# A change to a kernel

A Trainium2 kernel in raw Bass. Each change is traced through the code before it is run; then its result is given, and at the end why.

## The inputs

From the reference program:

~~~python
kernel_name = 'mk_xattn_ffn_d4_seqx_r4_b75f92'
~~~

The reference program's inputs, by name, type and shape:

~~~text
x: float32 [4, 512, 256]
ctx_1024: float32 [4, 1601, 256]
L0_xattn_wq_w: float32 [256, 256]
L0_xattn_wk_w: float32 [256, 256]
L0_xattn_wv_w: float32 [256, 256]
L0_xattn_dense_w: float32 [256, 256]
L0_xattn_wq_b: float32 [256]
L0_xattn_wk_b: float32 [256]
L0_xattn_wv_b: float32 [256]
L0_xattn_dense_b: float32 [256]
L0_ffn_Wg: float32 [256, 8]
L0_ffn_We: float32 [8, 256, 256]
L0_ffn_be: float32 [8, 256]
L1_xattn_Wq: float32 [256, 256]
L1_xattn_bq: float32 [256]
L1_xattn_Wk: float32 [256, 256]
L1_xattn_bk: float32 [256]
L1_xattn_Wv: float32 [256, 256]
L1_xattn_bv: float32 [256]
L1_xattn_Wo: float32 [256, 256]
L1_xattn_bo: float32 [256]
L1_ffn_W_router: float32 [256, 4]
L1_ffn_W1: float32 [4, 256, 1024]
L1_ffn_b1: float32 [4, 1024]
L1_ffn_Wo: float32 [1024, 256]
L1_ffn_bo: float32 [256]
L1_ffn_ln_gamma: float32 [256]
L1_ffn_ln_beta: float32 [256]
L2_xattn_Wq: float32 [256, 256]
L2_xattn_Wk: float32 [256, 256]
L2_xattn_Wv: float32 [256, 256]
L2_xattn_Wo: float32 [256, 256]
L2_ffn_w_shared_in: float32 [256, 512]
L2_ffn_w_shared_out: float32 [256, 256]
L2_ffn_w1_shared: float32 [256, 512]
L2_ffn_w2: float32 [8, 256, 256]
L2_ffn_w_gate: float32 [256, 8]
L2_ffn_gate_bias: float32 [8]
L3_xattn_Wq: float32 [256, 256]
L3_xattn_bq: float32 [256]
L3_xattn_Wk: float32 [256, 256]
L3_xattn_bk: float32 [256]
L3_xattn_Wv: float32 [256, 256]
L3_xattn_bv: float32 [256]
L3_xattn_Wo: float32 [256, 256]
L3_xattn_bo: float32 [256]
L3_ffn_W1: float32 [256, 128]
L3_ffn_b1: float32 [128]
L3_ffn_W2: float32 [128, 16]
L3_ffn_b2: float32 [16]
L3_ffn_Wg1: float32 [256, 128]
L3_ffn_bg1: float32 [128]
L3_ffn_Wg2: float32 [128, 1]
L3_ffn_bg2: float32 [1]
L3_ffn_expert_scales: float32 [16, 256]
L3_ffn_expert_biases: float32 [16, 256]
~~~

## The kernel

This version passes the check below. Parts that the changes do not touch are left out, as marked.

~~~python
from collections import Counter
from contextlib import ExitStack
import numpy as np
import concourse.bass as bass
from concourse import mybir
F32 = mybir.dt.float32
F32R = mybir.dt.float32r
BF16 = mybir.dt.bfloat16
I32 = mybir.dt.int32
U32 = mybir.dt.uint32
ALU = mybir.AluOpType
ACT = mybir.ActivationFunctionType
AX = mybir.AxisListType
P = 128
BATCH, SEQ, DM = 4, 512, 256
# ... lines 16 to 19 left out
KC = DM // P
# ... lines 21 to 23 left out
GROUPS = HEADS // GROUP
UNITS = BATCH * GROUPS
KEY_CHUNKS = [(k, min(P, CTX - k)) for k in range(0, CTX, P)]
KEY_BLOCKS = [(k, min(BANK, CTX - k)) for k in range(0, CTX, BANK)]
# ... lines 28 to 46 left out
FC = SEQ // P
# ... lines 48 to 60 left out
        self.sem, self.n = sem, 0
# ... lines 62 to 83 left out
    def sem(self, name):
        if name not in self.sems:
            self.sems[name] = self.top.enter_context(self.nc.semaphore(name))
        return self.sems[name]
    def sbuf(self, scope, name, shape, dt=F32):
        self.names += 1
        return scope.enter_context(self.nc.sbuf_tensor(f"{name}_{self.names}", shape, dt))
# ... lines 91 to 102 left out
    def at(self, step, j=0):
        return self.visit[step + (("bank", j),)]
    def filled(self, k):
        return self.sem(f"filled{k}")
# ... lines 107 to 114 left out
def spread(steps, begin, end):
    return [(begin + (i + 0.5) * (end - begin) / len(steps), step) for i, step in enumerate(steps)]
def in_order(placed):
    return [step for _, _, step in sorted((place, n, step) for n, (place, step) in enumerate(placed)) if step[0] != "idle"]
# ... lines 119 to 124 left out
def mm(e, dst, pairs, tile_position=None):
    for i, (lhsT, rhs) in enumerate(pairs):
        if tile_position is None:
            last = e.matmul(dst, lhsT, rhs, start=i == 0, stop=i == len(pairs) - 1)
        else:
            last = e.matmul(dst, lhsT, rhs, start=i == 0, stop=i == len(pairs) - 1, tile_position=tile_position)
    return last
def mm3(e, dst, items):
# ... lines 133 to 135 left out
    return mm(e, dst, passes)
# ... lines 137 to 142 left out
def x_final(c, f, b):
    if f < 0:
        return c.sem(f"x_in{b}"), 16
    if f == 3:
        return c.sem("f1_added"), c.nth["f1_add", f, b]
    if f == 7:
        return c.sem("f3_added"), c.nth["f3_row", f, 4 * b + 3]
    last = {0: ("proj", f, b, 3), 1: ("f0_biases", f, 4 * b + 3), 2: ("l1_proj", f, b, 2), 4: ("proj", f, b, 3),
            5: ("f2_routed", f, 4 * b + 3, E2 // 2 - 1), 6: ("proj", f, b, 3)}[f]
    k, v = c.at(last)
    return c.drained(k), v
# ... lines 154 to 166 left out
class Norm:
    def __init__(self, c):
        self.c = c
    def steps(self, f, b):
        return [("n_stats", f, b, i) for i in range(4)] + [
            ("n_power", f, b), ("n_root", f, b), ("n_rows", f, b, 0), ("n_rows", f, b, 2), ("idle",),
            ("n_turn", f, b, 0), ("n_turn", f, b, 2)]
# ... lines 174 to 205 left out
    def vector(self, e, step):
# ... lines 207 to 211 left out
        if kind == "n_stats":
            i = step[3]
            if i == 0:
                e.wait_ge(*x_final(c, f - 1, b))
# ... lines 216 to 251 left out
class Attention:
    def __init__(self, c, norm, f, tag, softmax, biased, after=None):
        self.c, self.norm, self.f, self.tag, self.softmax, self.biased, self.after = c, norm, f, tag, softmax, biased, after
# ... lines 255 to 267 left out
    def work(self, sc, mine):
# ... lines 269 to 284 left out
        if self.after:
            self.after.share(self)
# ... lines 287 to 291 left out
    def value_steps(self, b, begin, end):
        return [("values", self.f, b, i) for i in range(begin, end)]
    def cycle_steps(self, u, i):
# ... lines 295 to 299 left out
        steps = []
# ... lines 301 to 311 left out
        if self.softmax and u + 1 < UNITS:
# ... lines 313 to 317 left out
    def cycle_maxima(self, u, i):
# ... lines 319 to 321 left out
        return self.max_steps(ahead)[first:first + (5 if i < 6 else 2)] if ahead < UNITS else []
    def slot_steps(self, u, i):
        f, (b, g) = self.f, divmod(u, GROUPS)
        keys = [self.key_steps(b + 1, cc) for cc in range(KC)]
        steps = [("turn_acc", f, u - 1)] if self.softmax and u and i == 2 else []
# ... lines 327 to 331 left out
        elif g == 1:
            if i < 2 and b:
                steps += [("proj", f, b - 1, t) for t in (2 * i, 2 * i + 1)]
            if i >= 3 and b + 1 < BATCH:
                steps += [self.query_steps(b + 1)[0:1], self.query_steps(b + 1)[1:2], keys[0][0:1], keys[0][1:2]][i - 3]
        elif g == 2 and i < 4 and b + 1 < BATCH:
            steps += [keys[0][2:4], keys[1][0:1], keys[1][1:2], keys[1][2:4]][i]
        elif g == 3 and i > 1 and b + 1 < BATCH:
            steps += self.value_steps(b + 1, *((0, 1), (1, 3), (3, 4), (4, 6), (6, 7))[i - 2])
        others = {(0, 5): ("ctx", f, b + 1), (2, 1): ("half", f, 4 * b + 4, 0), (2, 4): ("half", f, 4 * b + 4, 1)}
        if (g, i) in others and b + 1 < BATCH:
            steps.append(others[g, i])
        return steps
    def behind_maxima(self, step):
        return self.softmax and step[2:4] >= (UNITS - 2, 10)
    def max_steps(self, u):
        return [("max", self.f, u, p, qt, i) for p in range(HALVES) for qt in range(SEQ // P) for i in range(MAX_SPLIT)]
    def plan(self, mine):
        c, f, softmax = self.c, self.f, self.softmax
        self.acc = 3 if softmax else 6
        if softmax:
            scores = misc = turns = first_values = Ring(0, 1, 2)
            maxima, prelude, tail = Ring(4, 6), Ring(4, 5, 6, 7), Ring(0, 1, 2, 4, 5, 6, 7)
        else:
            scores, misc, turns, first_values = Ring(0, 2, 4), Ring(7), Ring(0, 1, 2), Ring(7, 3)
            maxima, prelude = None, Ring(3, 4, 5, 7)
        ring, placed = {}, []
        def put(steps, begin, end, banks=None):
            ring.update(dict.fromkeys(steps, banks))
            placed.extend(spread(steps, begin, end))
        if 0 in mine:
            put(self.norm.steps(f, 0)[:8], -3.7, -3.6)
            put(self.norm.steps(f, 0)[9:], -2.45, -2.4, turns)
        for b in mine:
            if b:
                put(self.norm.steps(f, b), GROUPS * (b - 1) + 0.05, GROUPS * (b - 1) + 0.9, misc)
        put(self.key_steps(0, 0), -3.5, -2.5, prelude)
        put(self.query_steps(0)[:1], -2.35, -2.3, prelude)
        put([("half", f, 0, 0)], -2.28, -2.28)
        put(self.query_steps(0)[1:], -2.25, -2.2, prelude)
        put(self.key_steps(0, 1), -2, -1.6, prelude)
        put([("half", f, 0, 1)], -1.25, -1.25)
        for i, step in enumerate(self.value_steps(0, 0, 7)):
            at = -1.5 + 0.5 * (i // 3) + 0.01 * (i % 3)
            put([step], at, at, first_values)
        put([("warm", f)], -0.29, -0.29)
        if softmax:
            put([("ones", f, 1)], -1.5, -1.5)
            put([("ones", f, 2)], -1.1, -1.1)
            put(self.max_steps(0) + [("max_close", f, 0)], -1.2, -0.2, maxima)
            put(self.max_steps(1)[:2], -0.2, -0.15, maxima)
            put([("max_turn", f, 0)], -0.14, -0.14, misc)
            put(self.max_steps(1)[2:7], -0.13, 0, maxima)
        put([("unit", f, 1)], -1.1, -1.1)
        if self.biased:
            put([("fold", f)], -0.22, -0.22, misc)
        for u in range(UNITS):
            steps = [step for i in range(7) for step in self.cycle_steps(u, i)]
            put(steps, u, u + 1, misc)
# ... lines 391 to 394 left out
            if u + 2 < UNITS and (u + 2) % GROUPS:
                put([("unit", f, u + 2)], u + 0.02, u + 0.02)
        for b in range(BATCH):
            first = b * GROUPS
            if self.biased:
# ... lines 400 to 408 stand in the diff
        if softmax:
            put([("turn_acc", f, UNITS - 1)] + [("turn_ctx", f, BATCH - 1, t0) for t0 in (0, 2)], UNITS + 0.1, UNITS + 0.2, misc)
        put([("proj", f, BATCH - 1, t) for t in range(4)], UNITS + 0.3, UNITS + 0.4, misc)
        self.order = in_order(placed)
        one_bank = ("keys", "query", "values", "proj", "fold", "turn_acc", "turn_ctx", "max", "max_turn", "n_turn", "scores")
        one_bank += self.after.BANKED if self.after else ()
        self.exp_n, self.split_n, self.beside, seconds, last_max, n = {}, {}, {}, set(), {}, 0
        for step in self.order:
# ... lines 417 to 429 left out
            if kind in ("keys", "query"):
                kind = "early" if self.early(step) else "late"
                c.count[kind] += 1
                self.split_n[step] = c.count[kind]
    def load(self, e, first):
# ... lines 435 to 443 left out
        if first:
            for b in range(1, BATCH):
# ... lines 446 to 461 left out
    def load_context(self, e, b):
        c = self.c
        src = c.I["ctxT"][:, b, :].rearrange("(k p) s -> p k s", p=P)
        for n, (k0, kn) in enumerate(KEY_BLOCKS):
            e.dma_start(self.ctxT[:, :, k0:k0 + kn], src[:, :, k0:k0 + kn]).then_inc(c.sem(f"ctx_in{n}"), 16)
# ... lines 467 to 470 left out
    def unit_in(self, u, p):
        b, g = divmod(u, GROUPS)
        if g == 0:
            return self.c.sem(f"half_in{p}"), 16 * LOADS * (BATCH * self.past + b + 1)
        of_slot = [v for v in range(UNITS) if v % GROUPS and v % 3 == u % 3]
# ... lines 476 to 484 left out
    def tensor(self, e):
        c, f, softmax, norm = self.c, self.f, self.softmax, self.norm
        rows = STACK if softmax else PART_ROWS
        for step in self.order:
# ... lines 489 to 494 left out
            if kind == "keys":
                _, _, b, cc, n = step
                k0, kn = KEY_BLOCKS[n]
                if b == cc == n == 0:
                    self.wait_key_weights(e)
                if cc == 0:
                    e.wait_ge(c.sem(f"ctx_in{n}"), 16 * (BATCH * self.past + b + 1))
                mm(e, bank[:, 0:kn], [(self.wk[:, q, cc * P:(cc + 1) * P], self.ctxT[:, q, k0:k0 + kn])
                                      for q in range(KC)]).then_inc(c.filled(k), 1)
            elif kind == "query":
# ... lines 505 to 509 left out
                mm(e, bank, [(self.wq[:, q, cc * P:(cc + 1) * P], c.hT[:, q, rows_of(b)])
                             for q in range(KC)]).then_inc(c.filled(k), 1)
            elif kind == "values":
# ... lines 513 to 515 left out
                for n in range(len(KEY_BLOCKS) if i == 0 else 0):
                    e.wait_ge(c.sem(f"ctx_in{n}"), 16 * (BATCH * self.past + b + 1))
                k0, kn = KEY_CHUNKS[i]
                mm(e, bank[0:kn, 0:DM], [(self.ctxT[:, q, k0:k0 + kn], self.wv[:, q, :])
                                         for q in range(KC)]).then_inc(c.filled(k), 1)
            elif kind == "max":
# ... lines 522 to 528 left out
                for j in range(2):
                    at = slice(64 * j, 64 * j + PART_ROWS)
                    t = mm(e, c.bank(k + j)[:, 0:MAX_WIDTH], [(self.qst[u % 3][at, p, qt * P:(qt + 1) * P],
# ... lines 532 to 538 left out
            elif kind == "scores":
                _, _, u, kc, h0 = step
                k0, kn = KEY_CHUNKS[kc]
# ... lines 542 to 551 left out
                for h in range(h0, h0 + self.wide):
                    at = slice(64 * (h % 2), 64 * (h % 2) + rows)
                    t = mm(e, c.bank(k + h - h0)[0:kn, :], [(self.kst[u % 3][at, h // 2, k0:k0 + kn],
# ... lines 555 to 574 left out
            elif kind == "fold":
                e.wait_ge(c.sem("bv_spread"), c.nth[step])
                mm(e, bank[:, 0:DM], [(self.accs[:, q * P:(q + 1) * P], self.wo[:, q, :]) for q in range(KC)]).then_inc(c.filled(k), 1)
# ... lines 578 to 583 left out
            elif kind == "turn_ctx":
                _, _, b, t0 = step
                k0, v0 = c.at(("turn_acc", f, 4 * b + 3))
                e.wait_ge(c.drained(k0), v0)
                for j in range(2):
                    for q in range(KC):
                        at = (KC * j + q) * P
                        t = e.transpose(bank[:, at:at + P], self.crow[:, t0 + j, q * P:(q + 1) * P], c.ident[:, :])
                t.then_inc(c.filled(k), 1)
            elif kind == "proj":
                _, _, b, t = step
                if softmax:
                    k0, v0 = c.at(("turn_ctx", f, b, t - t % 2))
                    e.wait_ge(c.drained(k0), v0)
                elif t == 0:
                    e.wait_ge(c.sem("evacuated"), c.nth["evacuate", f, 4 * b + 3])
                left = self.cT if softmax else self.ctxn[b % 2]
                mm(e, bank[:, 0:DM], [(left[:, g, t * P:(t + 1) * P], self.wo[:, g, :])
                                      for g in range(left.shape[1])]).then_inc(c.filled(k), 1)
            elif self.after and self.after.owns(step):
                self.after.tensor_step(e, step)
            else:
                norm.tensor(e, step)
    def scalar(self, e):
        c, f, softmax, norm = self.c, self.f, self.softmax, self.norm
        for step in self.order:
            kind = step[0]
            if kind in ("keys", "query"):
                (k, v), (raw, hi, bias) = c.at(step), self.split_of(step)
                if not (softmax or self.early(step)):
# ... lines 614 to 622 left out
                if self.early(step):
# ... lines 624 to 659 left out
            elif kind == "turn_ctx":
                _, _, b, t0 = step
                k, v = c.at(step)
                if b and t0 == 0:
                    k0, v0 = c.at(("proj", f, b - 1, 3))
                    e.wait_ge(c.filled(k0), v0)
                e.wait_ge(c.filled(k), v)
                src = c.bank(k).rearrange("p (t q n) -> p q t n", q=KC, n=P)
                e.activation(self.cT[:, :, t0 * P:(t0 + 2) * P].rearrange("p q (t n) -> p q t n", n=P), src,
# ... lines 669 to 681 left out
        _, _, b, i = step
# ... lines 683 to 686 left out
        _, _, b, i = step
# ... lines 688 to 691 left out
    def split_of(self, step):
        if step[0] == "keys":
            _, _, b, cc, n = step
            k0, kn = KEY_BLOCKS[n]
# ... lines 696 to 700 left out
    def early(self, step):
# ... lines 702 to 709 left out
    def vector(self, e):
        c, f, softmax, norm = self.c, self.f, self.softmax, self.norm
        e.memset(c.bank(self.acc), 0.0).then_inc(c.sem("acc_zeroed"), 1)
        for step in self.order:
# ... lines 714 to 770 left out
            elif kind == "turn_acc":
# ... lines 772 to 774 left out
                if b and g == 0:
                    k0, v0 = c.at(("turn_ctx", f, b - 1, 2))
                    e.wait_ge(c.filled(k0), v0)
# ... lines 778 to 787 left out
            elif kind == "proj":
# ... lines 789 to 793 left out
                else:
                    e.wait_ge(*x_final(c, f - 1, b))
# ... lines 796 to 802 left out
        c, f, softmax, norm = self.c, self.f, self.softmax, self.norm
# ... lines 804 to 841 left out
    def wait_place(self, e, u):
        if u >= 3:
            e.wait_ge(*self.last_scores(u - 3))
        elif self.softmax:
            e.wait_ge(self.c.sem(f"ones{u}"), (0, 6).index(self.f) + 1)
# ... lines 847 to 887 left out
class Gates:
# ... lines 889 to 913 left out
    def vector(self, e, step):
# ... lines 915 to 942 left out
        elif kind == "g_hot":
            e.wait_ge(*self.last[g])
            e.wait_ge(c.sem(f"iota_made{self.f}"), 1)
            for i, o in enumerate(self.hot):
# ... lines 947 to 952 left out
    def weigh(self, e, g, weight):
        c, ts = self.c, tiles_of(g)
        e.wait_ge(*self.last[g])
        for i, o in enumerate(self.hot):
# ... lines 957 to 960 left out
    def logits(self, e, step, norm, w):
        c, _, g = self.c, *step[1:]
# ... lines 963 to 967 left out
        for i in range(4):
            t = 4 * g + i
            last = mm(e, c.bank(k)[:, i * n:(i + 1) * n], [(c.hT[:, q, t * P:(t + 1) * P], w[:, q, :]) for q in range(KC)])
# ... lines 971 to 981 left out
        self.c, self.f, self.norm = c, f, norm
# ... lines 983 to 998 left out
class FeedForward0:
    def __init__(self, c, norm, f):
        self.c, self.norm, self.f = c, norm, f
# ... lines 1002 to 1014 left out
    def work(self, sc, mine):
# ... lines 1016 to 1020 left out
        ring, placed = Ring(*range(8)), [(-0.14, ("f0_we", f))]
        for g in range(BATCH):
            ready = self.norm.steps(f, g) if g in mine else []
            ready += [("logits", f, g), ("h_split", f, g)] + self.gates.softmax_steps(g) + self.gates.largest_steps(g)
            ready += [("f0_shares", f, g), ("f0_weigh", f, g), ("idle",), ("f0_turn", f, g)]
# ... lines 1026 to 1028 left out
            placed += spread(ready, g - 0.9, g - 0.15) + spread(main, g, g + 1)
            if g + 1 < BATCH:
                placed += spread(self.norm.steps(f + 1, g)[:6], g + 1.1, g + 1.9)
        self.order = in_order(placed)
        for step in self.order:
            c.number(step, ring if step[0] in ("logits", "f0_turn", "f0_experts", "f0_biases", "n_turn") else None)
    def tensor(self, e):
        c, f, gates = self.c, self.f, self.gates
        for step in self.order:
# ... lines 1038 to 1057 left out
            elif kind == "f0_biases":
                t = step[2]
                k, v = c.at(step)
                if t % 4 == 0:
                    k0, v0 = c.at(("f0_turn", f, t // 4))
                    e.wait_ge(c.drained(k0), v0)
                if v > 1:
                    e.wait_ge(c.drained(k), v - 1)
                mm(e, c.bank(k)[:, 0:DM], [(self.dT[:, t * P:(t + 1) * P], self.be[:, :])]).then_inc(c.filled(k), 1)
# ... lines 1067 to 1071 left out
    def scalar(self, e):
        c, f = self.c, self.f
        for step in self.order:
# ... lines 1075 to 1097 left out
    def vector(self, e):
        c, f, gates, norm = self.c, self.f, self.gates, self.norm
        for step in self.order:
# ... lines 1101 to 1150 left out
    def gpsimd(self, e):
        self.gates.make_iota(e)
        for step in self.order:
# ... lines 1154 to 1161 left out
class Autocorrelation:
# ... lines 1163 to 1165 left out
        self.c, self.norm, self.f = c, norm, f
    def place(self, sc):
# ... lines 1168 to 1171 left out
        self.fwd, self.inv = c.sbuf(sc, "fwd", [P, FC, SEQ]), c.sbuf(sc, "inv", [P, FC, SEQ])
# ... lines 1173 to 1176 left out
    def load(self, e, first):
# ... lines 1178 to 1181 left out
        load_weight(e, self.inv, I["idft"], w_in)
# ... lines 1183 to 1186 left out
    def wait_weights(self, e):
        e.wait_ge(self.c.sem("l1_weights_in"), 160)
    def work(self, sc, mine):
        c, f, half = self.c, self.f, self.HALF
        self.ctx = [c.sbuf(sc, "ctx", [P, KC, SEQ]) for _ in range(BATCH)]
# ... lines 1192 to 1200 stand in the diff
            return [c.sbuf(sc, name, shape, dt) for _ in range(2)]
        self.corr, self.kern = both("corr", [half, SEQ]), both("kern", [half, SEQ])
        self.top8, self.idx, self.idxf = both("top8", [half, 8]), both("idx", [half, 8], U32), both("idxf", [half, 8])
        self.neg, self.tot, self.wts = both("neg", [half, 1]), both("tot", [half, 1]), both("wts", [half, 8])
        self.kernT = both("kernT", [P, FC, half])
# ... lines 1206 to 1228 stand in the diff
        for step in self.order:
            c.number(step, ring if step[0] in banked else None)
    def spectrum_steps(self, name, b):
        return [("l1_spec", self.f, name, b, f0) for f0 in (0, 2)]
    def columns(self, n):
# ... lines 1234 to 1240 left out
    def tensor(self, e):
        c, f, half = self.c, self.f, self.HALF
        for step in self.order:
            kind = step[0]
            if kind in ("l1_crow", "l1_dft", "l1_spec", "l1_corr", "l1_kturn", "l1_kspec", "l1_time", "l1_proj"):
# ... lines 1246 to 1249 left out
            if kind == "l1_crow":
                _, _, b, t0 = step
                e.wait_ge(c.sem(f"l1_ctx_in{b}"), 16)
                for j in range(2):
                    for q in range(KC):
                        at = (KC * j + q) * P
                        t = e.transpose(bank[:, at:at + P], self.ctx[b][:, q, (t0 + j) * P:(t0 + j + 1) * P], c.ident[:, :])
                t.then_inc(c.filled(k), 1)
            elif kind == "l1_dft":
# ... lines 1259 to 1261 left out
                if src == "h":
                    e.wait_ge(c.sem("l1_rows_made"), c.nth["l1_rows", f, b])
                else:
                    for t0 in (0, 2):
                        e.wait_ge(*self.made(("l1_crow", f, b, t0)))
                rows = (self.hrows if src == "h" else self.crows)[b % 2]
                mm(e, bank, [(rows[:, q, i * P:(i + 1) * P], self.fwd[:, q, :]) for q in range(FC)]).then_inc(c.filled(k), 1)
            elif kind == "l1_spec":
# ... lines 1270 to 1273 left out
                for j in range(2):
                    at = (f0 + j) * P
                    t = mm(e, bank[:, j * DM:(j + 1) * DM], [(src[:, q, at:at + P], self.w[name][:, q, :]) for q in range(KC)])
                t.then_inc(c.filled(k), 1)
            elif kind == "l1_corr":
# ... lines 1279 to 1281 left out
                mm(e, bank[0:half, :], [(re[:, 0, at], self.inv[:, 0, :]), (re[:, 1, at], self.inv[:, 1, :]),
                                        (im[:, 0, at], self.inv[:, 2, :]), (im[:, 1, at], self.inv[:, 3, :])]).then_inc(c.filled(k), 1)
            elif kind == "l1_kturn":
                n = step[2]
                e.wait_ge(c.sem("l1_kern"), n + 1)
                for q in range(FC):
                    t = e.transpose(bank[:, q * half:(q + 1) * half], self.kern[n][:, q * P:(q + 1) * P], c.ident[0:half, 0:half])
                t.then_inc(c.filled(k), 1)
            elif kind == "l1_kspec":
                n = step[2]
                e.wait_ge(*self.made(("l1_kturn", f, n)))
                for j in range(FC):
                    t = mm(e, bank[:, j * half:(j + 1) * half], [(self.fwd[:, q, j * P:(j + 1) * P], self.kernT[n][:, q, :])
                                                                 for q in range(FC)])
                t.then_inc(c.filled(k), 1)
# ... lines 1297 to 1303 stand in the diff
                for i in range(KC):
                    e.wait_ge(*self.made(("l1_time", f, b, i)))
                for j in range(2):
                    q0 = (t0 + j) * P
                    t = mm(e, bank[:, j * DM:(j + 1) * DM], [(self.turned[b % 2][:, q, q0:q0 + P], self.w["o"][:, q, :])
                                                             for q in range(KC)])
# ... lines 1310 to 1312 left out
    def spectrum(self, name, b):
        return self.vf[b] if name == "v" else self.freq["qk".index(name)]
    def scalar(self, e):
        c, f = self.c, self.f
        for step in self.order:
            kind = step[0]
            if kind == "l1_crow":
                _, _, b, t0 = step
# ... lines 1321 to 1324 left out
                e.activation(self.crows[b % 2][:, t0:t0 + 2, :].rearrange("p t d -> p (t d)"), c.bank(k),
# ... lines 1326 to 1347 left out
            elif kind == "l1_kturn":
# ... lines 1349 to 1351 left out
                e.activation(self.kernT[n][:, :, :].rearrange("p t n -> p (t n)"), c.bank(k)[:, 0:FC * self.HALF],
                             ACT.Copy).then_inc(c.drained(k), 1)
            elif kind == "l1_time":
                _, _, b, i = step
                k, v = c.at(step)
                e.wait_ge(*self.seen(("l1_proj", f, b - 2, 2) if b >= 2 else ("l1_spec", f, "q", b + 2, 2)))
# ... lines 1358 to 1361 left out
    def vector(self, e):
        c, f = self.c, self.f
        for step in self.order:
            kind = step[0]
            if kind == "l1_rows":
# ... lines 1367 to 1386 left out
            elif kind == "l1_prod":
# ... lines 1388 to 1408 left out
            elif kind == "l1_kspec":
                at = self.columns(step[2])
                k, v = c.at(step)
                view = c.bank(k)[:, 0:FC * self.HALF].rearrange("p (f n) -> p f n", n=self.HALF)
# ... lines 1413 to 1420 left out
            elif kind == "l1_out":
                self.delay(e, step)
            elif kind == "l1_proj":
                _, _, b, t0 = step
                k, v = c.at(step)
                rows = c.x[:, 4 * b + t0:4 * b + t0 + 2, :].rearrange("p t d -> p (t d)")
                e.wait_ge(c.sem("l1_biased"), c.nth["l1_bias", f, b])
# ... lines 1428 to 1431 left out
    def correlate(self, e, b):
# ... lines 1433 to 1437 left out
        for i, (qo, ko) in enumerate(self.PRODUCTS):
            p = self.prod[i % 2]
            if i >= 2:
                e.wait_ge(c.dve.sem, read[i - 2])
            elif b:
                e.wait_ge(c.sem("l1_crossed"), b)
            t = e.tensor_tensor(p[:, :, :], self.freq[0][:, qo:qo + 2, :], self.freq[1][:, ko:ko + 2, :], ALU.mult)
# ... lines 1445 to 1454 left out
            else:
                t.then_inc(c.sem("l1_crossed"), 1)
    def cross_spectrum(self, e, n):
        c, at = self.c, self.columns(n)
        re, qiki, im, qikr = (t[:, :, at] for t in self.cross)
        re0, qiki0, im0, hold = self.cross[0][0:1, 0, at], self.cross[1][0:1, 0, at], self.cross[2][0:1, 0, at], self.hold[:, at]
        e.wait_ge(c.sem("l1_crossed"), 2 * n + 2)
# ... lines 1462 to 1487 left out
        self.last = c.dve.count(e.tensor_scalar(wts[:, 0:TOP], wts[:, 0:TOP], tot[:, 0:1], None, ALU.mult))
    def delay(self, e, step):
        c, (_, f, b, i) = self.c, step
        e.wait_ge(c.sem("l1_delays"), b // 2 + 1)
        for f0 in (0, 2):
# ... lines 1493 to 1503 stand in the diff
                per_head = by[:, i, b * HEADS:(b + 1) * HEADS].unsqueeze(2).to_broadcast([P, HEADS, DH])
                a = c.dve.count(e.tensor_tensor(p[:, n, :].rearrange("p (h d) -> p h d", d=DH),
                                                vf[:, v, :].rearrange("p (h d) -> p h d", d=DH), per_head, ALU.mult))
            e.wait_ge(c.dve.sem, a)
            s = e.tensor_tensor(o[:, row, :], p1[:, n, :], p2[:, n, :], op)
        s.then_inc(c.sem("l1_out_made"), 1)
    def gpsimd(self, e):
# ... lines 1511 to 1514 left out
        for step in self.order:
            if step[0] == "l1_bias":
# ... lines 1517 to 1519 left out
                e.wait_ge(c.sem("l1_rows_made"), c.nth["l1_rows", f, b])
# ... lines 1521 to 1524 left out
    def sync(self, e):
        c = self.c
        for b in range(BATCH):
            e.dma_start(self.ctx[b][:, :, :],
                        c.I["ctxT"][:, b, 0:SEQ].rearrange("(k p) s -> p k s", p=P)).then_inc(c.sem(f"l1_ctx_in{b}"), 16)
class FeedForward1:
    PIECES = 1 + IC
    def __init__(self, c, norm, f):
        self.c, self.norm, self.f = c, norm, f
# ... lines 1534 to 1562 left out
    def work(self, sc, mine):
# ... lines 1564 to 1577 left out
        placed = [((-0.45, -0.4, 0.01)[n] if n < 3 else 0.09 * (n - 2), ("f1_piece", f, n)) for n in range(self.PIECES)]
        for g in range(BATCH):
            ready = self.norm.steps(f, g) if g in mine else []
            ready += [("logits", f, g)] + self.gates.largest_steps(g) + [("idle",), ("f1_turn", f, g), ("f1_half", f, g)]
            placed += spread(ready, g - 0.95, g - 0.35)
            placed += spread([("f1_expert", f, g, ex) for ex in range(E1)], g - 0.25, g - 0.2)
            placed += spread([("f1_first", f, g, i) for i in range(IC)], g, g + 0.75)
            placed += spread([("f1_second", f, g, i) for i in range(4)], g + 0.8, g + 1)
            placed.append((g + 0.4, ("f1_residual", f, g)))
            placed += spread([("f1_power", f, g), ("f1_root", f, g), ("f1_scale", f, g), ("idle",), ("f1_add", f, g)],
                             g + 1.05, g + 1.25)
            if g + 1 < BATCH:
                placed += spread(self.norm.steps(f + 1, g), g + 1.3, g + 1.7)
        self.order = in_order(placed)
        ring = Ring(*range(8))
        banked = ("logits", "f1_turn", "f1_expert", "f1_first", "f1_second", "n_turn")
        for step in self.order:
# ... lines 1595 to 1601 left out
    def tensor(self, e):
        c, f, gates = self.c, self.f, self.gates
        for step in self.order:
# ... lines 1605 to 1616 left out
            elif kind == "f1_expert":
# ... lines 1618 to 1620 left out
                mm(e, bank, [(self.pickb[:, ex, :], self.hotb[g % 2][:, :])]).then_inc(c.filled(k), 1)
            elif kind == "f1_first":
# ... lines 1623 to 1628 left out
                for ex in range(E1):
                    if i == 0:
                        for j, pair in enumerate(passes):
# ... lines 1632 to 1637 left out
                for j, pair in enumerate(passes):
                    t = e.matmul(bank, *pair, start=i > 0 and j == 0, stop=j == len(passes) - 1)
                t.then_inc(c.filled(k), 1)
            elif kind == "f1_second":
# ... lines 1642 to 1644 left out
                mm(e, bank[:, 0:DM], [(self.inner[:, j, i * P:(i + 1) * P], self.wo[:, j, :])
# ... lines 1646 to 1648 left out
    def scalar(self, e):
        c, f = self.c, self.f
        for step in self.order:
# ... lines 1652 to 1682 left out
    def vector(self, e):
        c, f, gates, norm = self.c, self.f, self.gates, self.norm
        low = c.dve.count(e.memset(gates.v[:, :, :], -3.4e38))
        for step in self.order:
# ... lines 1687 to 1725 left out
            elif kind == "f1_residual":
# ... lines 1727 to 1729 left out
                e.wait_ge(*x_final(c, f - 1, g))
# ... lines 1731 to 1821 left out
class FeedForward2:
    def __init__(self, c, norm, f):
        self.c, self.norm, self.f = c, norm, f
# ... lines 1825 to 1842 left out
    def work(self, sc, mine):
# ... lines 1844 to 1850 left out
        self.parts = [(name, k, slice(None)) for name in ("wsi", "w1", "wso") for k in range(KC)]
        self.parts += [("w2", k, slice(at, at + 2)) for k in range(KC) for at in range(0, E2, 2)]
        ring, placed = Ring(*range(8)), [(-0.14, ("f2_split", f))]
        for g in range(BATCH):
# ... lines 1855 to 1860 left out
            placed += spread(ready, g - 0.9, g - 0.15) + spread(main, g, g + 1)
            if g + 1 < BATCH:
                placed += spread(self.norm.steps(f + 1, g), g + 1.1, g + 1.9)
        self.order = in_order(placed)
        banked = ("logits", "f2_hidden", "f2_shared", "f2_routed", "n_turn")
        for step in self.order:
# ... lines 1867 to 1876 left out
    def tensor(self, e):
        c, f, gates = self.c, self.f, self.gates
        for step in self.order:
# ... lines 1880 to 1914 left out
    def scalar(self, e):
        c, f = self.c, self.f
        for step in self.order:
            kind = step[0]
            if kind == "f2_split":
                e.wait_ge(c.sem("f2_hidden_in"), 32)
                for name, q, part in self.parts:
# ... lines 1922 to 1926 left out
            elif kind == "f2_hidden":
# ... lines 1928 to 1934 left out
                if g >= 2:
                    k0, v0 = c.at(("f2_routed", f, 4 * (g - 2) + 3, E2 // 2 - 1))
                    e.wait_ge(c.filled(k0), v0)
# ... lines 1938 to 1942 left out
    def split_lo(self, e, k, sem):
        for n, (name, q, part) in enumerate(self.parts):
# ... lines 1945 to 1949 left out
    def vector(self, e):
        c, f, gates, norm = self.c, self.f, self.gates, self.norm
        for step in self.order:
# ... lines 1953 to 1972 left out
            elif kind == "f2_shared":
                t = step[2]
                k, v = c.at(step)
                if t % 4 == 0:
                    e.wait_ge(*x_final(c, f - 1, t // 4))
# ... lines 1978 to 2000 left out
    def gpsimd(self, e):
        c, f = self.c, self.f
        self.gates.make_iota(e)
        for step in self.order:
# ... lines 2005 to 2019 left out
class FeedForward3:
# ... lines 2021 to 2023 left out
        self.c, self.norm, self.f, self.rows_normed = c, norm, f, {}
    def place(self, sc):
# ... lines 2026 to 2033 left out
        self.places = c.sbuf(sc, "places", [P, self.STACKED])
# ... lines 2035 to 2045 left out
        for at in (0, self.LOW):
# ... lines 2047 to 2050 left out
    def prepare(self, e):
        c, low = self.c, self.LOW
        self.gates.make_iota(e)
        a = c.pool.count(e.memset(self.places[:, :], -1.0))
        e.wait_ge(c.sem(f"iota_made{self.f}"), 1)
        e.wait_ge(c.pool.sem, a)
        e.tensor_copy(self.places[:, 0:E3], self.gates.iota[:, :])
        e.tensor_copy(self.places[:, low:low + E3], self.gates.iota[:, :]).then_inc(c.sem("f3_places"), 1)
# ... lines 2059 to 2067 left out
    def batch_steps(self, g):
        f = self.f
        ready = [("f3_hidden", f, g, 0), ("f3_hidden", f, g, 1), ("f3_scores", f, g, 0), ("f3_scores", f, g, 1),
                 ("f3_rows", f, g)] + self.gates.softmax_steps(g) + self.gates.largest_steps(g)[:2]
        return ready + [("f3_hot", f, g), ("idle",), ("f3_turn", f, g), ("idle",)] + [("f3_row", f, t) for t in range(4 * g, 4 * g + 4)]
    def share(self, attention):
        place, rows, hot = attention.ctxT[:, :, :].rearrange("p k s -> p (k s)"), 4 * DM, 4 * self.STACKED
        self.left = ("values", attention.f, BATCH - 1, LAST_KC)
        self.loaded = attention.unit_in(UNITS - 1, 0)
        self.early = [place[:, i * SEQ:(i + 1) * SEQ] for i in range(2)] + [
            attention.qp.hi[0:self.STACKED, 0, :], place[:, 2 * SEQ:2 * SEQ + rows].rearrange("p (t d) -> p t d", d=DM),
            place[:, 2 * SEQ + rows:2 * SEQ + rows + hot].rearrange("p (t e) -> p t e", t=4)]
    def work(self, sc, mine):
        c, f = self.c, self.f
# ... lines 2082 to 2099 stand in the diff
    def tensor_step(self, e, step):
        c, f, gates, kind = self.c, self.f, self.gates, step[0]
        if kind in ("f3_hidden", "f3_scores", "f3_row"):
            k, v = c.at(step)
            if v > 1:
                e.wait_ge(c.drained(k), v - 1)
        if kind == "f3_hidden":
# ... lines 2107 to 2112 left out
            mm(e, c.bank(k), [(w[:, q, :], c.hT[:, q, rows_of(g)]) for q in range(KC)]).then_inc(c.filled(k), 1)
        elif kind == "f3_scores":
            _, _, g, j = step
            k0, v0 = c.at(("f3_hidden", f, g, j))
            e.wait_ge(c.drained(k0), v0)
            src, w, n = self.buffers(g)[j], (self.w2, self.wg2)[j], (E3, 1)[j]
            for i in range(4):
                t = mm(e, c.bank(k)[:, i * n:(i + 1) * n], [(src[:, i * P:(i + 1) * P], w[:, 0, :])])
            t.then_inc(c.filled(k), 1)
        elif kind == "f3_turn":
# ... lines 2123 to 2129 left out
        elif kind == "f3_row":
            t = step[2]
            k0, v0 = c.at(("f3_turn", f, t // 4))
            e.wait_ge(c.drained(k0), v0)
            if t == 0:
                e.wait_ge(c.sem("f3_split"), 1)
            mm(e, c.bank(k), [(self.buffers(t // 4)[2][:, t % 4 * P:(t % 4 + 1) * P], self.scale_bias[:, :])]).then_inc(c.filled(k), 1)
    def tensor(self, e):
        for step in self.order:
            self.tensor_step(e, step) if self.owns(step) else self.norm.tensor(e, step)
    def scalar_step(self, e, step):
        c, f, kind = self.c, self.f, step[0]
        if kind == "f3_hidden":
            _, _, g, j = step
            k, v = c.at(step)
            if g == j == 0:
# ... lines 2146 to 2152 stand in the diff
        elif kind == "f3_scores" and step[3] == 1:
            k, v = c.at(step)
            e.wait_ge(c.filled(k), v)
            e.activation(self.gate[:, tiles_of(step[2])], c.bank(k)[:, 0:4], ACT.Exp, scale=-1.0,
                         bias=self.minus_bg2[:, 0:1]).then_inc(c.drained(k), 1)
        elif kind == "f3_turn":
            g = step[2]
# ... lines 2160 to 2168 stand in the diff
            self.gates.scalar(e, step)
    def scalar(self, e):
        for step in self.order:
            self.scalar_step(e, step) if self.owns(step) else self.norm.scalar(e, step)
    def vector_step(self, e, step):
        c, f, gates, kind = self.c, self.f, self.gates, step[0]
        if kind == "f3_scores":
# ... lines 2176 to 2185 left out
            else:
                k0, v0 = c.at(("f3_scores", f, g, 0))
                e.wait_ge(c.drained(k), v)
                a = c.dve.count(e.tensor_scalar(gate, gate, 1.0, None, ALU.add))
                e.wait_ge(c.dve.sem, a)
                a = c.dve.count(e.reciprocal(gate, gate))
                e.wait_ge(c.drained(k0), v0)
                e.wait_ge(c.dve.sem, a)
                a = c.dve.count(e.tensor_tensor(rows, rows, over(gate, E3), ALU.mult))
# ... lines 2195 to 2205 stand in the diff
                a = c.dve.count(e.tensor_scalar(self.buffers(g)[3][:, i, :], c.x[:, t, :], c.meanvar[:, t, 0:1],
                                                c.rstd[:, t:t + 1], ALU.subtract, ALU.mult))
            self.rows_normed[g] = a
        elif kind == "f3_hot":
# ... lines 2210 to 2218 stand in the diff
            t = step[2]
            k, v = c.at(step)
            h = self.buffers(t // 4)[3][:, t % 4, :]
            e.wait_ge(c.dve.sem, self.rows_normed[t // 4])
            e.wait_ge(c.filled(k), v)
# ... lines 2224 to 2227 left out
    def vector(self, e):
        for step in self.order:
            self.vector_step(e, step) if self.owns(step) else self.norm.vector(e, step)
    def gpsimd_step(self, e, step):
        if step[0] == "f3_row":
# ... lines 2233 to 2236 left out
    def gpsimd(self, e):
        for step in self.order:
# ... lines 2239 to 2241 left out
class Phases:
    ENGINES = ("tensor", "vector", "scalar", "gpsimd")
    def __init__(self, c):
        self.c, norm = c, Norm(c)
# ... lines 2246 to 2248 left out
        self.all.append(self.all[6].after)
    def place(self):
        for chain in CHAINS:
            scopes = {f: ExitStack() for f in chain}
            for f in chain[::-1]:
                self.all[f].place(scopes[f])
            for f in chain:
                with ExitStack() as working:
                    self.all[f].work(working, range(BATCH) if f == 0 else [BATCH - 1])
# ... lines 2258 to 2267 left out
    def vector(self, e):
        for f, phase in enumerate(self.all):
# ... lines 2270 to 2272 left out
    def scalar(self, e):
        for f, phase in enumerate(self.all):
# ... lines 2275 to 2277 left out
    def gpsimd(self, e):
# ... lines 2279 to 2284 left out
        for chain in CHAINS:
            self.wait_left(e, chain[0])
            for f in chain:
                if f in (0, 2, 4, 6):
                    self.all[f].zero(e)
            for f in chain:
# ... lines 2291 to 2293 left out
    def sync(self, e):
        c = self.c
        for chain in CHAINS:
            self.wait_left(e, chain[0])
            for n, f in enumerate(chain):
                if n:
                    self.wait_loaded(e, chain[n - 1])
                self.all[f].load(e, f == 0)
            for f in chain:
# ... lines 2303 to 2305 left out
        for b in range(BATCH):
            e.wait_ge(*x_final(c, LAST_PHASE, b))
            e.dma_start(c.out[b].rearrange("(t p) d -> p t d", p=P), c.x[:, 4 * b:4 * b + 4, :]).then_inc(c.sem(f"store{b}"), 16)
        for b in range(BATCH):
# ... lines 2310 to 2332 left out
def dft_tables():
# ... lines 2334 to 2341 left out
    inv = np.concatenate([(np.cos(angle) * weight).T, (-np.sin(angle) * weight).T], 0)
    inv[half] = nyquist / n
    return fwd.astype(np.float32), inv.astype(np.float32)
# ... lines 2345 to 2355 left out
def kernel(**inputs):
# ... lines 2357 to 2370 left out
    out = nc.dram_tensor("out_dram", (BATCH, SEQ, DM), F32, kind="ExternalOutput").ap()
# ... lines 2372 to 2374 left out
~~~

## The check

Each version is built for the chip and then run in the instruction-level simulator with its race detector on. The run must end, and the outputs must be finite and agree with the reference within bounds. A version can fail by a data race, a semaphore race, a deadlock, NaN or inf, wrong values, a read of memory that it has not written, or a refusal by the build. The simulator fills memory that was never written with NaN and refuses most reads of bytes that still belong to an earlier tile. The race detector takes semaphore waits and drains, with what follows from them, as order. Queue order serves between TensorE's matmuls and transposes, except in the row-tile case below; on another engine it does not order a compute instruction's write after an earlier compute instruction's read, whatever the distance. It also counts as data races, when nothing orders them, two engines on one PSUM bank and 32-partition quadrant, reads included; two matmuls from different row tiles of one tiling mode into one bank and quadrant; and two Pool instructions in which different Q7 cores both read or both write the same 16 partitions, the cores being counted from each operand's start partition. A wait on an engine's compute instruction covers its earlier compute instructions. Most reads of SBUF or PSUM bytes last written under another tensor's name are refused, padding included.

## Change 1, to the kernel above

~~~diff
--- before.py
+++ after.py
@@ -400,9 +400,8 @@
                 put([("bias", f, b)], first + 0.6, first + 0.6)
             if b + 1 < BATCH and self.after:
                 put(self.norm.steps(f + 1, b), first + GROUPS + 1.9, first + GROUPS + 3.2, misc)
-                if b < 2:
-                    begin, end = ((-1.28, -0.65), (-0.6, 0.25))[b]
-                    put(self.after.batch_steps(b), UNITS + begin, UNITS + end, misc)
+                if b == 0:
+                    put(self.after.batch_steps(0), UNITS - 0.98, UNITS - 0.1, misc)
             elif b + 1 < BATCH:
                 put(self.norm.steps(f + 1, b), first + GROUPS + 1.9, min(first + GROUPS + 3.2, UNITS - 0.02), misc)
         put([("pv", f, UNITS - 1, LAST_KC), ("evacuate", f, UNITS - 1)], UNITS, UNITS)
@@ -1192,9 +1191,9 @@
         self.iota_i, self.iota = c.sbuf(sc, "iota_i", [P, SEQ], I32), c.sbuf(sc, "iota", [P, SEQ])
         self.hrows, self.crows = ([c.sbuf(sc, name, [P, FC, DM]) for _ in range(2)] for name in ("hrows", "crows"))
         self.turned = [c.sbuf(sc, "turned", [P, KC, SEQ]) for _ in range(2)]
-        self.freq = [c.sbuf(sc, "freq", [P, FC, DM]) for _ in range(2)]
+        self.freq, self.delayed = ([c.sbuf(sc, name, [P, FC, DM]) for _ in range(2)] for name in ("freq", "delayed"))
         self.vf = [c.sbuf(sc, "vf", [P, FC, DM]) for _ in range(BATCH)]
-        self.prod = [c.sbuf(sc, "prod", [P, 2, DM]) for _ in range(2)]
+        self.prod, self.parts = ([c.sbuf(sc, name, [P, 2, DM]) for _ in range(2)] for name in ("prod", "parts"))
         self.cross = [c.sbuf(sc, "cross", [P, 2, NB]) for _ in range(4)]
         self.hold = c.sbuf(sc, "hold", [1, NB])
         def both(name, shape, dt=F32):
@@ -1206,23 +1205,28 @@
         self.cr, self.ci, self.cr2 = (c.sbuf(sc, name, [P, 2, NB]) for name in ("cr", "ci", "cr2"))
         placed = []
         for b in mine:
-            placed += spread(self.norm.steps(f, b)[:6], b - 1, b - 0.1)
+            placed += spread(self.norm.steps(f, b)[:6], 0.02, 0.9)
         for b in range(BATCH):
-            placed += spread([("l1_crow", f, b, 0), ("l1_rows", f, b), ("l1_crow", f, b, 2)], b - 0.3, b + 0.05)
+            at = max(b - 0.6, -0.1)
+            placed += [(at, ("l1_rows", f, b))]
+            placed += spread([("l1_crow", f, b, t0) for t0 in (0, 2)], b - 0.12 if b else 0.18, b - 0.05 if b else 0.24)
             placed += spread([("l1_dft", f, src, b, i) for src in "hc" for i in range(KC)] + self.spectrum_steps("q", b)
-                             + self.spectrum_steps("k", b) + [("l1_prod", f, b)], b + 0.05, b + 1)
-        placed += [(BATCH + 0.5 * b - 0.1, ("l1_bias", f, b)) for b in range(BATCH)]
-        for n in range(2):
+                             + self.spectrum_steps("k", b) + [("l1_prod", f, b)], b, b + 0.98)
+            placed += [(BATCH + 0.1 * b, ("l1_bias", f, b))]
+        for n, at in enumerate((2, 4)):
             chain = [("l1_cross", f, n), ("l1_corr", f, n)] + [("l1_term", f, n, i) for i in range(TOP)]
-            at = 2 * n + 2
-            placed += spread(chain + [("idle",), ("l1_kturn", f, n), ("idle",), ("l1_kspec", f, n)], at, at + 1.7 - 0.1 * n)
-        for b, at in enumerate((3.3, 3.7, 4.02, 4.9)):
-            placed += spread(self.spectrum_steps("v", b), at, at + 0.2)
-        for b, at in enumerate((4.3, 5.1, 5.9, 6.5)):
-            placed += spread([("l1_out", f, b, i) for i in range(2)], at - 0.3, at - 0.02)
-            placed += spread([("l1_time", f, b, i) for i in range(KC)] + [("l1_proj", f, b, t0) for t0 in (0, 2)], at, at + 0.5)
-            if b + 1 < BATCH:
-                placed += spread(self.norm.steps(f + 1, b), at + 0.6, at + 1.3)
+            places = (2.02, 2.1, 2.2, 2.3, 2.4, 2.5, 2.6, 2.7) if n == 0 else (4.0, 4.12, 4.2, 4.21, 4.22, 4.23, 4.24, 4.25)
+            placed += zip(places, chain)
+            placed += [(2.8, ("l1_kturn", f, n)), (2.95, ("l1_kspec", f, n))] if n == 0 else [
+                (4.5, ("l1_kturn", f, n)), (4.6, ("l1_kspec", f, n))]
+        for b, at in enumerate((2.97, 3.27, 4.02, 4.75)):
+            placed += spread(self.spectrum_steps("v", b), at, at + 0.02)
+        for b, at in enumerate((3.3, 3.5, 4.77, 4.9)):
+            placed += spread([("l1_out", f, b, i) for i in range(2)], at, at + 0.1)
+        for b, places in enumerate(((4.3, 4.32, 4.4, 4.42), (4.55, 4.65, 4.7, 4.72), (5.1, 5.12, 5.3, 5.32), (5.2, 5.22, 5.4, 5.42))):
+            placed += zip(places, [("l1_time", f, b, i) for i in range(KC)] + [("l1_proj", f, b, t0) for t0 in (0, 2)])
+        for b, at in enumerate((5.0, 5.15, 5.42)):
+            placed += spread(self.norm.steps(f + 1, b), at, at + 0.3)
         self.order = in_order(placed)
         ring = Ring(*range(8))
         banked = ("l1_crow", "l1_dft", "l1_spec", "l1_corr", "l1_kturn", "l1_kspec", "l1_time", "l1_proj", "n_turn")
@@ -1297,7 +1301,7 @@
             elif kind == "l1_time":
                 _, _, b, i = step
                 e.wait_ge(c.sem("l1_out_made"), c.nth["l1_out", f, b, 1])
-                mm(e, bank, [(self.freq[b % 2][:, q, i * P:(i + 1) * P], self.inv[:, q, :])
+                mm(e, bank, [(self.delayed[b % 2][:, q, i * P:(i + 1) * P], self.inv[:, q, :])
                              for q in range(FC)]).then_inc(c.filled(k), 1)
             elif kind == "l1_proj":
                 _, _, b, t0 = step
@@ -1493,11 +1497,9 @@
             e.wait_ge(*self.made(("l1_spec", f, "v", b, f0)))
         if c.nth[step] > 1:
             e.wait_ge(c.sem("l1_out_made"), c.nth[step] - 1)
-        else:
-            e.wait_ge(c.sem("l1_crossed"), BATCH)
         if b >= 2:
             e.wait_ge(*self.seen(("l1_time", f, b - 2, KC - 1)))
-        o, vf, (p1, p2) = self.freq[b % 2], self.vf[b], self.prod
+        o, vf, (p1, p2) = self.delayed[b % 2], self.vf[b], self.parts
         for n, (v1, c1, v2, c2, row, op) in enumerate(((i, self.cr, 2 + i, self.ci, i, ALU.add),
                                                        (2 + i, self.cr2, i, self.ci, 2 + i, ALU.subtract))):
             for p, v, by in ((p1, v1, c1), (p2, v2, c2)):
@@ -2082,18 +2084,18 @@
         self.late = [[c.sbuf(sc, "relu", [P, SEQ])[:, :], c.sbuf(sc, "tanh", [P, SEQ])[:, :],
                       c.sbuf(sc, "hotT", [self.STACKED, SEQ], F32R)[:, :], c.sbuf(sc, "h", [P, 4, DM])[:, :, :],
                       c.sbuf(sc, "hot", [P, 4, self.STACKED])[:, :, :]]
-                     for _ in range(2)]
-        self.order = in_order(spread(self.norm.steps(f, 3), 0, 0.3) + spread(self.batch_steps(2), 0.02, 0.5)
-                              + spread(self.batch_steps(3), 0.32, 1))
+                     for _ in range(3)]
+        self.order = in_order(spread(self.batch_steps(1), -0.4, 0.15) + spread(self.norm.steps(f, 3), 0, 0.35)
+                              + spread(self.batch_steps(2), -0.1, 0.45) + spread(self.batch_steps(3), 0.37, 1))
         ring = Ring(*range(8))
         for step in self.order:
             c.number(step, ring if step[0] in self.BANKED + ("n_turn",) else None)
     BANKED = ("f3_hidden", "f3_scores", "f3_turn", "f3_row")
     def buffers(self, g):
-        return self.late[g - 2] if g >= 2 else self.early
-    def wait_place(self, e, g, before):
-        if g < 2:
-            k, v = self.c.at(self.left if g == 0 else before)
+        return self.late[g - 1] if g else self.early
+    def wait_place(self, e, g):
+        if g == 0:
+            k, v = self.c.at(self.left)
             e.wait_ge(self.c.filled(k), v)
     def owns(self, step):
         return step[0][:3] == "f3_" or step[0][:2] == "g_"
@@ -2146,7 +2148,7 @@
                 self.wait_weights(e)
                 a = c.act.count(e.activation(self.minus_bg2[:, :], self.bg2[:, :], ACT.Copy, scale=-1.0))
                 e.wait_ge(c.act.sem, a)
-            self.wait_place(e, g, ("f3_scores", f, g - 1, j))
+            self.wait_place(e, g)
             e.wait_ge(c.filled(k), v)
             e.activation(self.buffers(g)[j], c.bank(k), (ACT.Relu, ACT.Tanh)[j],
                          bias=(self.b1, self.bg1)[j][:, 0:1]).then_inc(c.drained(k), 1)
@@ -2160,9 +2162,6 @@
             k, v = c.at(step)
             if g == 0:
                 e.wait_ge(*self.loaded)
-            elif g == 1:
-                k0, v0 = c.at(("f3_row", f, 3))
-                e.wait_ge(c.filled(k0), v0)
             e.wait_ge(c.filled(k), v)
             e.activation(self.buffers(g)[2], c.bank(k)[0:self.STACKED, :], ACT.Copy).then_inc(c.drained(k), 1)
         else:
@@ -2195,11 +2194,7 @@
                 gates.last[g] = c.dve.sem, a
         elif kind == "f3_rows":
             g = step[2]
-            if g == 0:
-                k, v = c.at(self.left)
-                e.wait_ge(c.filled(k), v)
-            elif g == 1:
-                e.wait_ge(*x_final(c, f, 0))
+            self.wait_place(e, g)
             e.wait_ge(*x_final(c, f - 1, g))
             for i in range(4):
                 t = 4 * g + i
@@ -2210,9 +2205,6 @@
             g = step[2]
             e.wait_ge(*gates.last[g])
             e.wait_ge(c.sem("f3_places"), 1)
-            if g == 1:
-                k, v = c.at(("f3_turn", f, 0))
-                e.wait_ge(c.filled(k), v)
             e.tensor_tensor(self.buffers(g)[4], self.places[:, :].unsqueeze(1).to_broadcast([P, 4, self.STACKED]),
                             over(gates.idxf[:, tiles_of(g), 0], self.STACKED), ALU.is_equal).then_inc(c.sem("f3_hot"), 1)
         elif kind == "f3_row":
~~~

### Trace

1. Hunks in order.
 - Attention `plan`: for phase 6 only `batch_steps(0)` stays, at 15.02 to 15.9; batch 1 leaves.
 - Autocorrelation `work`: new `delayed` (2 × [P,4,256], 8 KiB) and `parts` (2 × [P,2,256], 4 KiB).
 - Same method: every place of the phase-2 steps changes.
 - `l1_time` on TensorE reads `delayed` instead of `freq`.
 - `delay`: writes `delayed` and `parts`; the wait `l1_crossed >= BATCH` goes.
 - FeedForward3: three `late` sets, batch 1 joins this order, `buffers` and `wait_place` change.
 - Removed waits for g == 1: `f3_scores` of batch 0 (scalar), `f3_row` 3 filled (scalar), `x_final(f, 0)` (vector), `f3_turn` 0 filled (vector).

2. Attention. Do the inputs of batch 0 exist at 15.02? `norm.steps(7, 0)` stands at 5.9 to 7.2. `self.left`, the last values step of batch 3, is issued in unit 12. The steps only move later, and `wait_place` still waits for `self.left` before `early[0]` and `early[1]` are overwritten in `ctxT`. `f3_turn` keeps `e.wait_ge(*self.loaded)` for `qp.hi`. The banks are numbered from the same order, and `drained(k), v - 1` guards each reuse.

3. Phase-2 front. The norm of batch 3, first six steps, now lies at 0.02 to 0.9. `n_stats` waits for `x_final(1, 3)`, a step of phase 1, which precedes all of this on every queue. `l1_rows` sits at -0.1, 0.4, 1.4, 2.4, so rows of batch 3 follow their root step. For batches 0 to 2 FeedForward0 places `norm.steps(f + 1, g)[:6]`.

4. Trips of the transform loop, nine steps over 0.98, 0.109 apart. Batch 0: h at 0.054 and 0.163, crow at 0.195 and 0.225, c at 0.272 and 0.381, q at 0.49 and 0.60, k at 0.71 and 0.82, prod at 0.926. The crow steps precede c, which waits for them. Batch 2: crow at 1.8975 and 1.9325, c from 2.272. Batch 3: crow at 2.8975 and 2.9325. Rows of batch 2 (1.4) reuse `hrows[0]`, last read at 0.163. Rows of batch 3 (2.4) reuse `hrows[1]`, last read at 1.163. The guard lines of `l1_rows` are left out, but whatever reader they name lies earlier in the order.

5. Does the chain stay in order? Chain 0: cross 2.02 waits `l1_crossed >= 2`, prod of batch 1 being at 1.926; corr 2.1; terms 2.2 to 2.7; kturn 2.8 waits `l1_kern >= 1`; kspec 2.95. Chain 1: cross 4.0 waits for 4, prod of batch 3 being at 3.926; corr 4.12; terms 4.2 to 4.25; kturn 4.5; kspec 4.6. `zip(places, chain)` would cut the chain if TOP exceeded 6, as there are eight places and two are cross and corr. TOP is in a left-out line; `wts[:, 0:TOP]` in an eight-wide tile bounds it only at 8. A top-k of int(ln 512) = 6 fits eight places exactly. This stays a small open risk.

6. Outputs of the delay step. Places: batch 0 at 3.325 and 3.375, batch 1 at 3.525 and 3.575, batch 2 at 4.795 and 4.845, batch 3 at 4.925 and 4.975. Spectra v at about 2.98, 3.28, 4.03, 4.76 each precede their reader. `l1_delays >= b // 2 + 1` needs kspec at 2.95 or 4.6, both earlier.

7. Is the dropped `l1_crossed >= 4` still needed? It protected `freq` and `prod`, which prod of batch 3 (3.926) still uses while batch 0 is delayed at 3.325. The delay now touches neither: `o` is `delayed`, `p1, p2` are `parts`. Within one step n = 0 and n = 1 fill different slices of `parts`. Across steps `l1_out_made >= nth - 1` covers the earlier subtract and add. Each add waits for `c.dve.sem` at `a`, which covers both products.

8. `delayed[b % 2]` for batch 2 waits `seen(l1_time, 0, 1)` at 4.32, before 4.795. Batch 3 waits for l1_time of batch 1 at 4.65, before 4.925. The readers wait for `nth["l1_out", f, b, 1]` = 2, 4, 6, 8: 3.375 before 4.3, 3.575 before 4.55, 4.845 before 5.1, 4.975 before 5.2. All four rows are written: out i fills rows i and 2 + i. No unwritten read and no cycle.

9. `turned`: the scalar drain of l1_time waits for spec q of batch 2 or 3 (2.60, 3.60), or l1_proj of batch 0 or 1 at 4.42 or 4.72, before 5.1 and 5.2. Bias sits at 4.0, 4.1, 4.2, 4.3, before the projections at 4.4, 4.7, 5.3, 5.4. `nth` keeps batch order in every counter.

10. Next norm: the spans 5.0–5.3, 5.15–5.45, 5.42–5.72 now overlap. Are the row buffers clobbered? Spacing is 0.0273. Batch 0: rows 5.177 and 5.205, turns 5.259 and 5.286. Batch 1: stats from 5.164, rows 5.327 and 5.355, turns 5.409 and 5.436. Batch 2: rows near 5.60. So rows to turns never interleave between batches; only stats and power of one run beside rows or turns of another. Stats wait for `l1_proj` at 4.42, 4.72 and 5.32, ahead of 5.014, 5.164 and 5.434.

11. FeedForward3. Batch 1 uses `late[0]`, batch 2 `late[1]`, batch 3 `late[2]`, each once in the kernel. The four removed waits protected `early` when batch 1 reused it after batch 0; `self.late[g - 1] if g else self.early` ends that sharing. `f3_rows` still waits `x_final(c, f - 1, g)`. The norm of phase 7, batch 1, runs in attention at 9.9 to 11.2 and that of batch 2 at 13.9 to 15.2; batch 3 finishes by 0.35, before its batch steps at 0.37.

12. Counter order: the row steps are the last four of a batch. Batch 1 ends at 0.15, batch 2's rows start near 0.34, batch 3's later, so `f3_row` and `f3_hot` counts stay in batch order. `rows_normed[g]` is set at emission before its reader. Gate state shown is indexed by `tiles_of(g)`; batches 2 and 3 overlapped already. The rest of Gates is left out.

13. Aliasing: the third late set and the new phase-2 tiles may lie where earlier working tiles were. Their first use comes no sooner than that of the existing tiles, and the phase-entry waits are in left-out lines. Space grows by 12 KiB in phase 2 and about 11 KiB in phase 7; the totals cannot be formed. The listed phase-2 tiles are near 120 KiB against about 208 KiB usable, with x, hT and later weights unseen. Operands keep their old engines, dtypes and shapes.

14. Weighing: every printed wait names a step that is earlier in the order, and each lost wait goes with a lost sharing. The riskiest new access is the write of `delayed` and `parts` beside the products still running, closed by `o, vf, (p1, p2) = self.delayed[b % 2], self.vf[b], self.parts`. Left open are space, TOP and the unseen phase borders. The forecast is a pass.

Verdict before the run: it passes the check (chance of passing: 82 in 100).

### Result

The version passed the check. It also gave the right result on a Trainium2 chip.

## Why change 1 passed

A near version deadlocked:

~~~text
DeadlockException: Deadlock detected!
simulate(): machine quiescent with 27 timeline(s) still parked — deadlock:
  core 0 I-18841: parked on SemWait { wait: SyncWait { sync_type: semaphore, id: 110, ant_name: Some("filled6"), wait_mode: sem_ge_imm, wait_value: Some(279), wait_reg: None }, receive_overhead_ns: 7 }
  core 0 I-25013: parked on SemWait { wait: SyncWait { sync_type: semaphore, id: 123, ant_name: Some("filled2"), wait_mode: sem_ge_imm, wait_value: Some(328), wait_reg: None }, receive_overhead_ns: 8 }
[cut]
~~~

From that version to this one:

~~~diff
--- before.py
+++ after.py
@@ -1210,5 +1210,5 @@
             at = max(b - 0.6, -0.1)
             placed += [(at, ("l1_rows", f, b))]
-            placed += spread([("l1_crow", f, b, t0) for t0 in (0, 2)], b - 0.12 if b else 0.3, b - 0.05 if b else 0.34)
+            placed += spread([("l1_crow", f, b, t0) for t0 in (0, 2)], b - 0.12 if b else 0.18, b - 0.05 if b else 0.24)
             placed += spread([("l1_dft", f, src, b, i) for src in "hc" for i in range(KC)] + self.spectrum_steps("q", b)
                              + self.spectrum_steps("k", b) + [("l1_prod", f, b)], b, b + 0.98)
~~~

The place most easily broken is the hand-set schedule of the autocorrelation. All TensorE steps go out in `self.order`, so a step that waits on a result of a later TensorE step never ends. `l1_dft` with source "c" waits on `e.wait_ge(*self.made(("l1_crow", f, b, t0)))` for `t0` 0 and 2, and those rows come from TensorE transposes.

The nine transform steps of batch 0 are spread over 0 to 0.98, so the first "c" step falls at about 0.272. This version's `0.18` and `0.24` put the transposes at 0.195 and 0.225, ahead of it. The near version's `0.3` and `0.34` put them at 0.31 and 0.33, behind it. TensorE would then stand at the "c" step while the transposes that feed it wait behind on the same queue.

That fits "machine quiescent with 27 timeline(s) still parked". The two printed waits, `filled6` at 279 and `filled2` at 328, are likely engines waiting for TensorE results that never came; the message does not name the step. Batches 1 to 3 have their transposes before their whole number in both versions and were never at risk.

The deciding rule comes from the code: a queue is emitted in `self.order`, and a wait must not depend on a later entry of its own queue.

The trace in hindsight. The forecast was right. Step 4 decided it: crow at 0.195 and 0.225, the first "c" transform at 0.272, with the note that the latter waits for the former. The final step named `delayed` and `parts` as the riskiest access, while the near run shows how narrow the margin of step 4 was. Step 4 on the reuse guards of `l1_rows`, step 5 on TOP, step 12 on where batch 2's row steps start, and step 13 on space and aliasing rested partly on left-out lines. The pass settles space for the build, and order and values for this schedule in the simulator. The correct chip result is separate evidence; it proves no margin.

To carry over. When hand-set places reorder one engine's queue, compute the place of each producer and of the first step on the same queue that waits for its result, especially for the first batch, where a special-case constant replaces the regular offset.
